# A change to a kernel

A Trainium2 kernel in Tile. Each change is traced through the code before it is run; then its result is given, and at the end why.

## The inputs

From the reference program:

~~~python
kernel_name = 'mk_cond_resid_d2_seqx_r2_5c0246'
~~~

The reference program's inputs, by name, type and shape:

~~~text
x: float32 [64, 128, 512]
cond_1024: float32 [64, 512]
L0_cond_W_f: float32 [512, 512]
L0_cond_b_f: float32 [512]
L0_cond_W_i: float32 [512, 512]
L0_cond_b_i: float32 [512]
L0_cond_W_h: float32 [512, 512]
L0_cond_b_h: float32 [512]
L1_cond_W_z: float32 [512, 512]
L1_cond_U_z: float32 [512, 512]
L1_cond_C_z: float32 [512, 512]
L1_cond_b_z: float32 [512]
L1_cond_W_r: float32 [512, 512]
L1_cond_U_r: float32 [512, 512]
L1_cond_C_r: float32 [512, 512]
L1_cond_b_r: float32 [512]
L1_cond_W: float32 [512, 512]
L1_cond_U: float32 [512, 512]
L1_cond_C: float32 [512, 512]
L1_cond_b: float32 [512]
~~~

## The kernel

This version passes the check below. Lines that stand in the diff are not repeated here, as marked.

~~~python
import itertools
from contextlib import ExitStack
import concourse.bass as bass
import concourse.tile as tile
from concourse import mybir
from concourse.masks import make_identity
from concourse._compat import with_exitstack
F32 = mybir.dt.float32
AF = mybir.ActivationFunctionType
ALU = mybir.AluOpType
PSUM = bass.MemoryType.PSUM
P = 128
@with_exitstack
def kernel_body(
    ctx: ExitStack,
    tc: tile.TileContext,
    x: bass.AP,
    cond: bass.AP,
    W_f: bass.AP,
    b_f: bass.AP,
    W_i: bass.AP,
    b_i: bass.AP,
    W_h: bass.AP,
    b_h: bass.AP,
    W_z: bass.AP,
    U_z: bass.AP,
    C_z: bass.AP,
    b_z: bass.AP,
    W_r: bass.AP,
    U_r: bass.AP,
    C_r: bass.AP,
    b_r: bass.AP,
    W: bass.AP,
    U: bass.AP,
    C_h: bass.AP,
    b: bass.AP,
    out: bass.AP,
):
    nc = tc.nc
    B, S, D = x.shape
    K = D // P
    GB = 4
    NG = B // GB
    NT = GB * S
    TB = P // GB
    S1 = S + 1
    NP = GB * S1 + 1
# ... lines 48 to 54 stand in the diff
    work = ctx.enter_context(tc.tile_pool(name="work", bufs=1))
    psum = ctx.enter_context(tc.tile_pool(name="psum", bufs=2, space=PSUM))
    def pin(instruction):
        return tc.keep_in_program_order(instruction)
    dram = ctx.enter_context(
        tc.tile_pool(name="dram", bufs=1, space=bass.MemoryType.DRAM)
    )
    x2d = [dram.tile([NG // 2, K, P, NT], F32, name=f"x2d{s}") for s in range(2)]
    w_rows = wpool.tile([P, K, 3, D], F32, tag="wa", name="w_rows")
    def load_w_rows(c, n):
        nc.sync.dma_start(w_rows[:, c, n, :], (W_f, W_i, W_h)[n][c * P : (c + 1) * P, :])
    x_rows = {}
    def load_x(g, tb, tag="x", bufs=2):
        rows = work.tile([P, D], F32, tag=tag, bufs=bufs, name=f"x_{g}_{tb}")
        nc.sync.dma_start(
            rows,
            x[g * GB : (g + 1) * GB, tb * TB : (tb + 1) * TB, :].rearrange("b t d -> t b d"),
        )
# ... lines 73 to 79 stand in the diff
    load_w_rows(0, 1)
    load_w_rows(0, 2)
    cond_sb = work.tile([B, D], F32, tag="x", bufs=2, name="cond_sb")
    nc.sync.dma_start(cond_sb, cond)
    for c in range(1, K):
        for n in range(3):
            load_w_rows(c, n)
    zeros = const.tile([P, SB], F32, name="zeros")
    nc.gpsimd.memset(zeros, 0.0)
    ident = const.tile([P, P], F32, name="ident")
    make_identity(nc, ident)
    warm = const.tile([1, 1], F32, name="warm")
    nc.gpsimd.memset(warm, 0.0)
    pin(nc.scalar.activation(warm, warm, AF.Sigmoid))
    fs = [const.tile([P, NP], F32, name=f"f{n}") for n in range(2)]
    is_ = [const.tile([P, NP], F32, name=f"i{n}") for n in range(2)]
    border = const.tile([P, NP], F32, name="border")
    first = const.tile([P, NP], F32, name="first")
    for t in (fs[0], is_[0], border):
        nc.gpsimd.memset(t, 0.0)
    for t in (fs[1], is_[1], first):
        nc.vector.memset(t, 0.0)
    idle = psum.tile([P, NT], F32, tag="p1", name="idle")
    for n in (NT, P):
        pin(nc.tensor.matmul(idle[:SB, :n], lhsT=zeros, rhs=fs[1][:, :n], start=True, stop=True))
    nc.gpsimd.memset(border[:, 0:NP:S1], 1.0)
    def by_batch(t):
        return t[:, 1:NP].rearrange("p (b t) -> p b t", t=S1)[:, :, :S]
    def transposed(dst, rows, n=P, m=K, copy=nc.scalar.copy):
        tp = psum.tile([P, m, n], F32, tag="tp", name="tp")
        for k in range(m):
            pin(nc.tensor.transpose(tp[:, k, :], rows[:, k * P : (k + 1) * P], ident[:n, :n]))
        pin(copy(dst, tp))
    def tie(instruction, to):
        tc.add_manual_dep(
            instruction.ins,
            to.ins.name,
            mybir.DependencyInfo(mybir.DependencyClass.Sync, mybir.DependencyReason.DATA),
            reason="order",
        )
    W0 = wpool.tile([P, K, 3, K, P], F32, tag="wb", name="W0")
    xT = {}
    def w0_transposed(c, n, copy=nc.scalar.copy):
        transposed(W0[:, c, n], w_rows[:, c, n, :], copy=copy)
    def x_transposed(g, tb, copy=nc.scalar.copy):
        if tb == 0:
            xT[g] = work.tile([P, K, NT], F32, tag="xt", bufs=2, name=f"xT_{g}")
        transposed(xT[g][:, :, tb * P : (tb + 1) * P], x_rows.pop((g, tb)), copy=copy)
    biasT = const.tile([P, 1, 3 * K], F32, name="biasT")
    condT = const.tile([P, K, B], F32, name="condT")
    hidden = {}
    def gate(g, c, n):
        p = psum.tile([P, NT], F32, tag=f"p{n}", name=f"p{n}_{g}_{c}")
        blocks = [slice(0, NT)]
        if (g, c, n) == (0, 0, 0):
            copies = (nc.vector.tensor_copy, nc.scalar.copy)
            blocks = [slice(tb * P, (tb + 1) * P) for tb in range(K)]
            w0_transposed(0, 0)
            for tb in range(2):
                x_transposed(0, tb, copy=copies[tb % 2])
        for tb, tokens in enumerate(blocks):
            for k in range(K):
                pin(
                    nc.tensor.matmul(
                        p[:, tokens],
                        lhsT=W0[:, c, n, k, :],
                        rhs=xT[g][:, k, tokens],
                        start=(k == 0),
                        stop=(k == K - 1),
                    )
                )
            if len(blocks) > 1 and tb + 2 < K:
                x_transposed(0, tb + 2, copy=copies[tb % 2])
            elif len(blocks) > 1 and tb + 2 == K:
                transposed(biasT, bias0, n=3 * K, m=1)
                w0_transposed(0, 1)
        return p.rearrange("p (t b) -> p b t", b=GB)
    def add_hidden(g, c, x2=None, ts=slice(0, S)):
        if x2 is None:
            x2 = work.tile([P, NT], F32, tag="x2", bufs=3, name=f"x2_{g}_{c}")
        added = pin(
            nc.gpsimd.tensor_tensor(
                x2.rearrange("p (t b) -> p t b", b=GB)[:, ts],
                xT[g][:, c, :].rearrange("p (t b) -> p t b", b=GB)[:, ts],
                by_batch(hidden[g, c]).rearrange("p b t -> p t b")[:, ts],
                ALU.add,
            )
        )
# ... lines 168 to 176 stand in the diff
        return pin(nc.gpsimd.tensor_tensor(h, i, h, ALU.add))
    def chunk_products(g, c):
        f, i = fs[c % 2], is_[c % 2]
        fb, ib = by_batch(f), by_batch(i)
        p = gate(g, c, 0)
        pin(nc.scalar.activation(fb, p, AF.Sigmoid, bias=biasT[:, 0, c : c + 1]))
        if g == 0 and c == 0:
            w0_transposed(0, 2)
        elif g == 0 and c + 1 < K:
            w0_transposed(c + 1, 0)
        p = gate(g, c, 1)
        pin(nc.scalar.activation(ib, p, AF.Sigmoid, bias=biasT[:, 0, K + c : K + c + 1]))
        if g == 0 and c == 0:
            transposed(condT, cond_sb, n=B)
            w0_transposed(1, 0)
        elif g == 0 and c + 1 < K:
            w0_transposed(c + 1, 1)
        if g + 1 < NG:
            for tb in ((), (0,), (1, 2), (3,))[c]:
                x_transposed(g + 1, tb)
        p = gate(g, c, 2)
        if g == 0 and c + 1 < K:
# ... lines 199 to 208 stand in the diff
        beside = [
            pin(
                nc.gpsimd.tensor_copy(
                    first[:, 0 : NP - 1 : S1], condT[:, c, g * GB : (g + 1) * GB]
                )
            )
# ... lines 215 to 223 stand in the diff
            pin(nc.vector.tensor_tensor(f, f, h, ALU.mult))
            fb = by_batch(f)
            pin(nc.scalar.activation(fb, fb, AF.Copy, bias=EPS))
            pin(nc.vector.tensor_tensor(i, i, h, ALU.mult))
        if between:
            between(normed)
        else:
            normed()
    def chunk_new(g, c, p):
        f, i = fs[c % 2], is_[c % 2]
        bias = biasT[:, 0, 2 * K + c : 2 * K + c + 1]
        ib = by_batch(i)
        pin(nc.vector.scalar_tensor_tensor(ib, p, bias, ib, ALU.add, ALU.mult))
        pin(nc.vector.tensor_tensor_scan(i, i, f, 0.0, ALU.add, ALU.mult))
    def chunk_retained(g, c):
        f, i, h = fs[c % 2], is_[c % 2], hidden[g, c]
        pin(
            nc.vector.tensor_tensor_scan(
                h[:, ::-1], f[:, ::-1], border[:, ::-1], 0.0, ALU.mult, ALU.add
            )
        )
        pin(nc.vector.tensor_tensor(i[:, : NP - 1], i[:, : NP - 1], h[:, 1:], ALU.mult))
# ... lines 246 to 298 stand in the diff
                pin(
                    nc.tensor.matmul(
                        p[q * SB : (q + 1) * SB],
                        lhsT=lhsT(k),
                        rhs=part(wk, q),
                        start=(start and k == 0),
                        stop=(stop and k == len(w) - 1),
# ... lines 306 to 524 stand in the diff
            elif t == S - 2:
                ts = slice(t - 2, t + 1)
            elif t % 4 == 3:
                ts = slice(t - 3, t + 1)
            else:
# ... lines 530 to 539 stand in the diff
            if g + 1 < NG and c == 0:
                load_x(g + 1, 0)
                load_x(g + 1, 1)
            p = chunk_products(g, c)
            if g + 1 < NG and 0 < c < K - 1:
                load_x(g + 1, c + 1)
# ... lines 546 to 556 stand in the diff
        if g == 0:
# ... lines 558 to 583 stand in the diff
        st0.x_products(2)
# ... lines 585 to 628 stand in the diff
    "L1_cond_W_z", "L1_cond_U_z", "L1_cond_C_z", "L1_cond_b_z",
    "L1_cond_W_r", "L1_cond_U_r", "L1_cond_C_r", "L1_cond_b_r",
    "L1_cond_W", "L1_cond_U", "L1_cond_C", "L1_cond_b",
]
_OUTS = [((64, 128, 512), "float32")]
def kernel(**inputs):
    import numpy as _np
    import concourse.bacc as _bacc
    import concourse.tile as _tile
    from concourse import mybir as _mybir
    from concourse.bass_utils import run_bass_kernel_spmd as _run
    nc = _bacc.Bacc("TRN2", target_bir_lowering=False, num_devices=1)
    arrays, args = {}, []
    for name in _INS:
        a = _np.ascontiguousarray(inputs[name])
        arrays[f"in_{name}_dram"] = a
        args.append(nc.dram_tensor(f"in_{name}_dram", a.shape, _mybir.dt.from_np(a.dtype), kind="ExternalInput").ap())
    for i, (shape, dtype) in enumerate(_OUTS):
        dt = _mybir.dt.from_np(_np.dtype(dtype))
        args.append(nc.dram_tensor(f"out_{i}_dram", shape, dt, kind="ExternalOutput").ap())
    with _tile.TileContext(nc) as tc:
        kernel_body(tc, *args)
    r = _run(nc, [arrays], core_ids=[0])
    got = tuple(r.results[0][f"out_{i}_dram"] for i in range(len(_OUTS)))
    return got[0]
~~~

## The check

Each version is built for the chip and then run in the instruction-level simulator with its race detector on. The run must end, and the outputs must be finite and agree with the reference within bounds. A version can fail by a data race, a semaphore race, a deadlock, NaN or inf, wrong values, a read of memory that it has not written, or a refusal by the build. The simulator fills memory that was never written with NaN and refuses most reads of bytes that still belong to an earlier tile. Tile gives a tile its slot at its first write; tiles of one tag take their slots in the order in which the code first writes them, while other ready work may be reordered; a deadlock over slots is found when the kernel is built.

## Change 1, to the kernel above

~~~diff
--- before.py
+++ after.py
@@ -48,7 +48,6 @@
     Q = 4
     C = P // Q
     SB = B // 2
-    HP = P // 2
     EPS = 1e-8
     const = ctx.enter_context(tc.tile_pool(name="const", bufs=1))
     wpool = ctx.enter_context(tc.tile_pool(name="wpool", bufs=1))
@@ -73,7 +72,7 @@
         x_rows[g, tb] = rows
     load_w_rows(0, 0)
     for tb in range(K):
-        load_x(0, tb, tag="h", bufs=5)
+        load_x(0, tb, tag="h", bufs=4)
     bias0 = const.tile([3 * K, P], F32, name="bias0")
     for n, v in enumerate((b_f, b_i, b_h)):
         nc.scalar.dma_start(bias0[n * K : (n + 1) * K, :], v.rearrange("(c p) -> c p", p=P))
@@ -168,9 +167,12 @@
         if ts.stop == S:
             nc.sync.dma_start(x2d[g // (NG // 2)][g % (NG // 2), c], x2)
         if g == NG - 1 and ts.start == 0:
-            pin(nc.scalar.copy(streams[1].windows[0][:, c, NG // 2 - 1], x2[:, : TW * GB]))
+            for j in range(K):
+                nc.sync.dma_start(
+                    windows[0, 1][j][c * C : (c + 1) * C, NG - 1], x2[j * C : (j + 1) * C, : TW * GB]
+                )
         return added
-    def sums(g, c, ts=None):
+    def sums_of_chunk(g, c, ts=None):
         h, i = hidden[g, c], is_[c % 2]
         if ts is not None:
             h, i = by_batch(h)[:, :, ts], by_batch(i)[:, :, ts]
@@ -199,10 +201,9 @@
             for n in range(1 if c == 0 else 2, 3):
                 w0_transposed(c + 1, n)
         return p
-    spare = []
     def chunk_norm(g, c, between=None):
         f, i = fs[c % 2], is_[c % 2]
-        h = work.tile([P, NP], F32, tag="h", bufs=5, name=f"h_{g}_{c}")
+        h = work.tile([P, NP], F32, tag="h", bufs=4, name=f"h_{g}_{c}")
         hidden[g, c] = h
         total = pin(nc.vector.scalar_tensor_tensor(h, f, EPS, i, ALU.add, ALU.add))
         pin(nc.vector.reciprocal(h, h))
@@ -215,9 +216,7 @@
         ]
         if g > 0 or c > 0:
             before = (g, c - 1) if c else (g - 1, K - 1)
-            beside += [sums(*before), add_hidden(*before)]
-        if spare:
-            beside.append(spare.pop(0)())
+            beside += [sums_of_chunk(*before), add_hidden(*before)]
         for instruction in beside:
             tie(instruction, total)
         def normed():
@@ -246,53 +245,41 @@
     def chunk_initial(g, c):
         h = hidden[g, c]
         pin(nc.vector.tensor_tensor_scan(h, fs[c % 2], first, 0.0, ALU.mult, ALU.add))
-    GATES = range(3)
-    def load_weights(name, ws, tag):
+    def load_weights(name, ws, tag, by_part=True):
         t = wpool.tile([P, K, 3, D], F32, tag=tag, name=name)
         for n, w in enumerate(ws):
-            nc.sync.dma_start(t[:, :, n, :], w.rearrange("(k p) e -> p k e", p=P))
+            if by_part:
+                for j in range(K):
+                    nc.sync.dma_start(
+                        t[:, j, n, :], w.rearrange("(q j c) e -> j q c e", q=Q, c=C)[j]
+                    )
+            else:
+                nc.sync.dma_start(t[:, :, n, :], w.rearrange("(k p) e -> p k e", p=P))
         return t
     def part(w, q):
-        return w.rearrange("p g (j q c) -> p g j q c", q=Q, c=C)[:, :, :, q, :]
+        return w[:, :, q * P : (q + 1) * P]
+    bias1 = const.tile([P, 3, P], F32, name="bias1")
     def conditioning():
-        bias1 = const.tile([P, 3, P], F32, name="bias1")
         for n, b_ in enumerate((b_r, b_z, b)):
             for q in range(Q):
-                rows = b_.rearrange("(j q c) -> q j c", q=Q, c=C)[q]
                 nc.sync.dma_start(
-                    bias1[q * SB : (q + 1) * SB, n].rearrange("p (j c) -> p j c", c=C),
-                    rows.partition_broadcast(SB),
-                )
-        cw = load_weights("cw", (C_r, C_z, C_h), "wa")
-        ps = [psum.tile([P, 3, P], F32, tag="tp", name=f"pv{s}") for s in range(2)]
-        for s in range(2):
-            for k in range(K):
-                for j in range(K):
-                    for q in range(Q):
-                        pin(
-                            nc.tensor.matmul(
-                                ps[s][q * SB : (q + 1) * SB, :, j * C : (j + 1) * C],
-                                lhsT=condT[:, k, s * SB : (s + 1) * SB],
-                                rhs=part(cw[:, k], q)[:, :, j],
-                                start=(k == 0 and j == 0),
-                                stop=(k == K - 1),
-                                skip_group_check=True,
-                            )
-                        )
+                    bias1[q * SB : (q + 1) * SB, n],
+                    b_[q * P : (q + 1) * P].partition_broadcast(SB),
+                )
+        cw = load_weights("cw", (C_r, C_z, C_h), "wa", by_part=False)
         vs = []
         for s in range(2):
+            p = psum.tile([P, 3, P], F32, tag="tp", name=f"pv{s}")
+            matmuls(p, lambda k: condT[:, k, s * SB : (s + 1) * SB], [cw[:, k] for k in range(K)])
             whole = const.tile([P, 3, P], F32, name=f"whole_v{s}")
-            pin(nc.vector.tensor_tensor(whole, ps[s], bias1, ALU.add))
-            v = const.tile([P, 2, 3, HP], F32, name=f"v{s}")
-            halves = whole.rearrange("p g (n e) -> p n g e", n=2)
-            pin(nc.scalar.copy(v[:, 0], halves[:, 0]))
-            pin(nc.vector.tensor_tensor(v[:, 1], halves[:, 1], halves[:, 0], ALU.subtract))
-            vs.append((whole, v))
+            pin(nc.vector.tensor_tensor(whole, p, bias1, ALU.add))
+            vs.append(whole)
         return vs
-    RZ, HH = slice(0, 2), slice(2, 3)
-    TW = 16
+    TW = 8
+    NX = S // TW
     HC = K // 2
-    out_parts = out.rearrange("b t (j q c) -> q b t j c", q=Q, c=C)
+    TH = TW // 2
+    out_parts = out.rearrange("b t (q e) -> q b t e", q=Q)
     def matmuls(p, lhsT, w, start=True, stop=True):
         for k, wk in enumerate(w):
             for q in range(Q):
@@ -306,219 +293,339 @@
                         skip_group_check=True,
                     )
                 )
-    def winograd_weights():
+    def differences(b1, b2, t):
+        (b11, b12), (b21, b22) = b1, b2
+        t1, t2, t3, t4 = t
+        return [(t1, b12, b11), (t2, b22, t1), (t3, b22, b12), (t4, b21, t2)]
+    def outer_weights():
         (b11, b12), (b21, b22) = (
             [[w_x[:, i * HC + k, :, n * 2 * P :][:, :, : 2 * P] for k in range(HC)] for n in range(2)]
             for i in range(2)
         )
         t = wpool.tile([P, 4, HC, 3, 2 * P], F32, tag="wc", name="w_t")
         t1, t2, t3, t4 = ([t[:, n, k] for k in range(HC)] for n in range(4))
-        differences = []
-        for k in range(HC):
-            differences += [
-                (t1[k], b12[k], b11[k]),
-                (t2[k], b22[k], t1[k]),
-                (t3[k], b22[k], b12[k]),
-                (t4[k], b21[k], t2[k]),
+        ds = [
+            d
+            for k in range(HC)
+            for d in differences((b11[k], b12[k]), (b21[k], b22[k]), [t[:, n, k] for n in range(4)])
+        ]
+        return (b11, b21, b22, t1, t2, t3, t4), ds
+    OPERANDS = (
+        (("x", 0, 0), 0), (("x", 0, 1), 1), (("s", 1), 4), (("s", 0), 3), (("s", 3), 2),
+        (("s", 2), 5), (("x", 1, 1), 6),
+    )
+    inner_weights = {}
+    def quarters(n):
+        w_ = w_products[OPERANDS[n][1]]
+        return [[w_[k][:, :, j * P : (j + 1) * P] for j in range(2)] for k in range(HC)]
+    def inner_differences(n, t):
+        inner_weights[n] = t
+        return differences(*quarters(n), t)
+    def subtracts(ds, n):
+        for dst, a, b_ in itertools.islice(ds, n):
+            pin(nc.vector.tensor_tensor(dst, a, b_, ALU.subtract))
+    windows = {}
+    x4 = {}
+    def load_window(w, s=None, groups=None):
+        first_, n = (0, NG) if s is None else (s * NG // 2, groups or NG // 2)
+        windows[w, s] = []
+        for j in range(K):
+            t = work.tile([P, NG, TW * GB], F32, tag="xw", bufs=3, name=f"xw{w}_{s}_{j}")
+            windows[w, s].append(t)
+            for s_ in range(2):
+                a, b_ = max(first_, s_ * NG // 2), min(first_ + n, (s_ + 1) * NG // 2)
+                if a >= b_:
+                    continue
+                for q in range(Q):
+                    nc.sync.dma_start(
+                        t[q * C : (q + 1) * C, a:b_],
+                        x2d[s_][
+                            a - s_ * NG // 2 : b_ - s_ * NG // 2, q, j * C : (j + 1) * C,
+                            w * TW * GB : (w + 1) * TW * GB,
+                        ].rearrange("g c n -> c g n"),
+                    )
+    def gathers(w, s=None):
+        groups = slice(0, NG) if s is None else slice(s * NG // 2, (s + 1) * NG // 2)
+        for h in (2 * w, 2 * w + 1):
+            if h not in x4:
+                x4[h] = work.tile([P, K, TH, B], F32, tag="x4", bufs=5, name=f"x4_{h}")
+        for j in range(K):
+            rows = windows[w, s][j].rearrange("p g (t b) -> p t g b", b=GB)
+            for i in range(2):
+                dst = x4[2 * w + i][:, j].rearrange("p t (g b) -> p t g b", b=GB)
+                yield lambda dst=dst, rows=rows, i=i: pin(
+                    nc.scalar.copy(dst[:, :, groups], rows[:, i * TH : (i + 1) * TH, groups])
+                )
+    def x_of(st, t):
+        return x4[t // TH][:, :, t % TH, st.batches]
+    banks = {}
+    class Outer:
+        def __init__(self, group, n):
+            self.group, self.n = group, n
+            self.number = 7 * (group - 1) + n
+            self.left = OPERANDS[n][0]
+            self.copied = 0
+        def a(self, m, k):
+            if self.left[0] == "s":
+                return sums[self.left[1]][:, k, m]
+            _, i, j = self.left
+            return x4[2 * self.group + i].rearrange("p k (m s) b -> p k m (s b)", m=2)[:, j * HC + k, m]
+        def s(self, n):
+            self.need(n)
+            return inner_sums[self.number % 2][:, n]
+        def need(self, n):
+            while (self.number, n) not in taken:
+                assert take_sums(1)
+        def free(self, block):
+            while (block in unread):
+                read(1)
+        def product(self, bank, a, w_, start=False):
+            pin(
+                nc.tensor.matmul(
+                    banks[bank], lhsT=a, rhs=w_, start=start, stop=True, skip_group_check=True
+                )
+            )
+        def continued(self, to, of):
+            def copy():
+                self.free(to)
+                pin(nc.scalar.copy(banks[to], banks[of]))
+                self.copied += 1
+                if to == (1, 1):
+                    to_read.append((self, to))
+                    unread.add(to)
+            to_copy.append(copy)
+        def shared(self):
+            def copy():
+                commons.append(commons.pop(0))
+                self.common = commons[-1]
+                pin(nc.scalar.copy(self.common, banks["s"]))
+                shared_to_copy.remove(copy)
+            shared_to_copy.append(copy)
+        def ends(self, block):
+            to_read.append((self, block))
+            unread.add(block)
+        def products(self):
+            n, t = self.n, inner_weights[self.n]
+            w_ = quarters(n)
+            def p1():
+                self.free((0, 0))
+                state["begun"] = self.number
+                if self.left[0] == "s":
+                    self.need(0)
+                self.product((0, 0), self.a(0, 0), w_[0][0], start=True)
+                self.continued((0, 1), (0, 0))
+            def p2():
+                while shared_to_copy:
+                    shared_to_copy[0]()
+                self.product("s", self.s(0), t[0], start=True)
+                self.shared()
+            def p3():
+                assert self.copied == 1
+                self.product((0, 1), self.s(1), t[1])
+                self.continued((1, 0), (0, 1))
+            def p4():
+                self.product((0, 0), self.a(0, 1), w_[1][0])
+                self.ends((0, 0))
+            def p5():
+                assert self.copied == 2
+                self.product((1, 0), self.s(2), t[2])
+                self.continued((1, 1), (1, 0))
+            def p6():
+                self.product((0, 1), self.s(3), w_[1][1])
+                self.ends((0, 1))
+            def p7():
+                assert self.copied == 3
+                self.product((1, 0), self.a(1, 1), t[3])
+                self.ends((1, 0))
+            return [(p1, True), (p2, False), (p3, True), (p4, False), (p5, True), (p6, False), (p7, True)]
+        def read(self, block):
+            (m, j), n, r = block, self.n, banks[block]
+            unread.discard(block)
+            if j == 1 or block == (1, 1):
+                if not hasattr(self, "common"):
+                    shared_to_copy[0]()
+                pin(nc.vector.tensor_tensor(r, r, self.common, ALU.add))
+            u, s5, c = (acc[:, i, m, j] for i in range(3))
+            v1, v21 = v_x[:, j], v_x[:, 2 + j]
+            dst, other = ((u, v1), (c, u), (u, u), (s5, v21), (c, s5), (u, u), (u, u))[n]
+            pin(nc.vector.tensor_tensor(dst, r, other, ALU.add))
+            if n == 1:
+                self.store(c, 0, m, j)
+            elif n == 4:
+                pin(nc.gpsimd.tensor_tensor(c, c, u, ALU.add))
+                self.store(c, 0, m, 2 + j)
+            elif n == 5:
+                pin(nc.gpsimd.tensor_tensor(s5, s5, u, ALU.add))
+                self.store(s5, 1, m, 2 + j)
+            elif n == 6:
+                self.store(u, 1, m, j)
+        def store(self, block, i, m, q):
+            t = TH * i + 2 * m
+            stored.update((TW * self.group + t_, q) for t_ in (t, t + 1))
+            nc.sync.dma_start(
+                shares_d[self.group % len(shares_d)][t : t + 2, :, q].rearrange("t s b e -> (t s) b e"),
+                block.rearrange("p g e -> p (g e)"),
+            )
+    to_copy, shared_to_copy = [], []
+    to_read, unread = [], set()
+    sums_to_take, taken = [], set()
+    stored = set()
+    state = {"begun": -1, "placed": 0}
+    def copies():
+        while to_copy:
+            to_copy.pop(0)()
+    def read(n):
+        for _ in range(min(n, len(to_read))):
+            o, block = to_read.pop(0)
+            o.read(block)
+    def sum_tasks(group):
+        x_ = [[x4[2 * group + i][:, j * HC : (j + 1) * HC].rearrange("p k t b -> p k (t b)") for j in range(2)] for i in range(2)]
+        s_ = [t.rearrange("p k m e -> p k (m e)") for t in sums]
+        base = 7 * (group - 1)
+        def inner(n):
+            o = Outer(group, n)
+            (a11, a12), (a21, a22) = [[o.a(m, k) for k in range(2)] for m in range(2)]
+            t = [inner_sums[o.number % 2][:, i] for i in range(4)]
+            return [
+                (o.number - 1, (o.number, i), d)
+                for i, d in enumerate(wsums(a11, a12, a21, a22, t))
             ]
-        return (b11, b21, b22, t1, t2, t3, t4), iter(differences)
-    banks = []
-    def product_psum():
-        if banks:
-            return banks.pop()
-        n = product_psum.n = product_psum.n + 1
-        p = psum.tile([P, 2, 3, HP], F32, tag=("p1", "p2", "tp")[n % 3], name=f"m{n}")
-        banks.append(p[:, 1])
-        return p[:, 0]
-    product_psum.n = 0
-    to_fill = []
-    to_read = []
-    def fill(n):
-        n = min(n, len(to_fill))
-        for _ in range(n):
-            unit, reads = to_fill.pop(0)
-            unit()
-            to_read.extend(reads)
+        def wsums(a11, a12, a21, a22, t):
+            t1, t2, t3, t4 = t
+            return [
+                (t1, a21, a22, ALU.add),
+                (t2, t1, a11, ALU.subtract),
+                (t3, a11, a21, ALU.subtract),
+                (t4, a12, t2, ALU.subtract),
+            ]
+        outer = [
+            (base - 1, ("s", group, i), d)
+            for i, d in enumerate(wsums(x_[0][0], x_[0][1], x_[1][0], x_[1][1], s_))
+        ]
+        third = [(base + 3, *outer[2][1:])]
+        return (
+            inner(0) + outer[:2] + inner(1) + outer[3:] + inner(2) + inner(3) + third
+            + inner(4) + inner(5) + inner(6)
+        )
+    def take_sums(n):
+        for m in range(n):
+            if not sums_to_take or sums_to_take[0][0] > state["begun"]:
+                return m
+            _, name, a = sums_to_take.pop(0)
+            pin(nc.gpsimd.tensor_tensor(*a))
+            taken.add(name)
         return n
-    def idle_products(n):
-        if n:
-            p = product_psum()
-            for _ in range(n):
-                matmuls(p, lambda _: zeros, w_products[0][:1])
-    def read_all():
-        while to_read:
-            to_read.pop(0)()
+    ahead = []
+    def place(target):
+        chained = set()
+        while state["placed"] < target and ahead:
+            o, f, chain = ahead[0]
+            if chain and o in chained:
+                break
+            ahead.pop(0)
+            f()
+            if chain:
+                chained.add(o)
+            state["placed"] += 1
+    def direct(st, t):
+        return t < (12 if st.s == 0 else 8)
     class Stream:
         def __init__(self, s):
             self.s = s
-            self.whole_v, self.v = vs[s]
+            self.whole_v = vs[s]
             self.batches = slice(s * SB, (s + 1) * SB)
             self.h = self.hT = None
             self.g = psum.tile([P, 3, P], F32, tag="p0", name=f"g{s}")
             self.rz = fs[s][:, : 4 * P].rearrange("p (n e) -> p n e", e=P)
-            self.x4 = [const.tile([P, 4, P], F32, name=f"x4_{s}_{n}") for n in range(2)]
-            self.s4 = [const.tile([P, 4, 2, HP], F32, name=f"s4_{s}_{n}") for n in range(2)]
-            self.windows = {}
-        def take_scratch(self, scratch):
-            n = 6 * P
-            self.xz = [
-                scratch[:, m * n : (m + 1) * n].rearrange("p (t g e) -> p t g e", t=2, g=3)
-                for m in range(2)
-            ]
-            self.sums = scratch[:, 2 * n : 3 * n].rearrange("p (n g e) -> p n g e", n=4, g=3)
-        def load_window(self, w, groups=NG // 2):
-            t = work.tile([P, K, NG // 2, TW * GB], F32, tag="xw", bufs=4, name=f"xw{self.s}_{w}")
-            self.windows[w] = t
-            for k in range(K):
-                nc.sync.dma_start(
-                    t[:, k, :groups],
-                    x2d[self.s][:groups, k, :, w * TW * GB : (w + 1) * TW * GB].rearrange(
-                        "g p n -> p g n"
-                    ),
-                )
-        def gather(self, n):
-            for instruction in self.gather_parts(n):
-                instruction()
-        def gather_parts(self, n):
-            t = 4 * n
-            rows = self.windows[t // TW].rearrange("p k g (t b) -> p t (k g) b", b=GB)
-            x4, s4 = self.x4[n % 2], self.s4[n % 2]
-            pin(
-                nc.scalar.copy(
-                    x4.rearrange("p t (m b) -> p t m b", b=GB), rows[:, t % TW : t % TW + 4]
-                )
-            )
-            blocks = x4.rearrange("p (m t) (i e) -> p t i m e", t=2, i=2)
-            a11, a12, a21, a22 = (blocks[:, t_, i] for t_ in range(2) for i in range(2))
-            s1, s2, s3, s4_ = (s4[:, m] for m in range(4))
-            return [
-                lambda a=a: pin(nc.gpsimd.tensor_tensor(*a))
-                for a in (
-                    (s1, a21, a22, ALU.add),
-                    (s2, s1, a11, ALU.subtract),
-                    (s3, a11, a21, ALU.subtract),
-                    (s4_, a12, s2, ALU.subtract),
-                )
-            ]
-        def queue_pair(self, m):
-            n, pair = m // 2, m % 2
-            x4, s4 = self.x4[n % 2], self.s4[n % 2]
-            c1, c2 = (
-                [self.xz[m % 2][:, t, :, i * HP : (i + 1) * HP] for i in range(2)] for t in range(2)
-            )
-            u, s5, w, u3 = (self.sums[:, i] for i in range(4))
-            v1, v21 = self.v[:, 0], self.v[:, 1]
-            b11, b21, b22, t1, t2, t3, t4 = w_products
-            def block(t, i):
-                return x4[:, 2 * pair + t, i * HP : (i + 1) * HP]
-            def add(dst, p, other):
-                return lambda: pin(nc.vector.tensor_tensor(dst, p, other, ALU.add))
-            def add_beside(dst, a, b_):
-                return lambda: pin(nc.gpsimd.tensor_tensor(dst, a, b_, ALU.add))
-            def product(a, w_, reads):
-                p = []
-                def unit(k):
-                    if k == 0:
-                        p.append(product_psum())
-                    matmuls(
-                        p[0], lambda _: a[:, k * SB : (k + 1) * SB], w_[k : k + 1],
-                        start=(k == 0), stop=(k == HC - 1),
-                    )
-                for k in range(HC):
-                    last = k == HC - 1
-                    to_fill.append(
-                        (
-                            (lambda k=k: unit(k)),
-                            [lambda: [f() for f in reads(p[0])]] if last else [],
-                        )
-                    )
-            product(block(0, 0), b11, lambda p: [add(u, p, v1)])
-            product(block(0, 1), b21, lambda p: [add(c1[0], p, u)])
-            product(s4[:, 1, pair], t2, lambda p: [add(u, p, u)])
-            product(s4[:, 0, pair], t1, lambda p: [add(s5, p, v21)])
-            product(s4[:, 3, pair], b22, lambda p: [add(w, p, s5), add_beside(c1[1], w, u)])
-            product(s4[:, 2, pair], t3, lambda p: [add(u3, p, u), add_beside(c2[1], u3, s5)])
-            product(block(1, 1), t4, lambda p: [add(c2[0], p, u3)])
-        def put_share(self, t):
-            pin(nc.scalar.copy(self.g, self.xz[t // 2 % 2][:, t % 2]))
+            self.share = None
+        def load_share(self, t):
+            assert all((t, q) in stored for q in range(Q)), (self.s, t)
+            self.share = work.tile([P, 3 * P], F32, tag="xz", bufs=3, name=f"xz{self.s}_{t}")
+            rows = shares_d[t // TW % len(shares_d)][t % TW, self.s]
+            nc.sync.dma_start(self.share, rows.rearrange("q b e -> (q b) e"))
+        def put_share(self):
+            pin(nc.scalar.copy(self.g, self.share.rearrange("p (g e) -> p g e", e=P)))
         def put_v(self):
             pin(nc.scalar.copy(self.g, self.whole_v))
         def x_products(self, t):
-            x_ = self.x4[t // 4 % 2][:, t % 4]
+            x_ = x_of(self, t)
             matmuls(
-                self.g,
-                lambda k: x_[:, k * SB : (k + 1) * SB],
-                [w_x[:, k] for k in range(K)],
-                start=False,
-                stop=False,
+                self.g, lambda k: x_[:, k], [w_x[:, k] for k in range(K)], start=False, stop=False
             )
-        def step(self, t, n_fill=7, idle=(0, 0), share=True, filler=None, between=None):
-            rz, rh, rhT = self.rz[:, 0:2], self.rz[:, 2], self.rz[:, 3]
-            r, z = self.rz[:, 0], self.rz[:, 1]
-            reads = to_read[:]
-            to_read.clear()
-            def read(n):
-                for _ in range(min(n, len(reads))):
-                    reads.pop(0)()
+        def step(self, t, filler=None, between=None, targets=(0, 0)):
+            r, z, rh, rhT = (self.rz[:, n] for n in range(4))
             h_, hT_, g = self.h, self.hT, self.g
+            def of_state(n, xT_):
+                matmuls(
+                    g[:, n : n + 1],
+                    lambda k: xT_[:, k * SB : (k + 1) * SB],
+                    [w_s[:, k, n : n + 1] for k in range(K)],
+                    start=False,
+                )
+            copies()
+            if t + 1 < S and not direct(self, t + 1):
+                self.load_share(t + 1)
             if t == 0:
-                pin(nc.scalar.activation(rz, g[:, RZ], AF.Sigmoid))
+                pin(nc.scalar.activation(z, g[:, 1], AF.Sigmoid))
             else:
-                matmuls(
-                    g[:, RZ],
-                    lambda k: hT_[:, k * SB : (k + 1) * SB],
-                    [w_s[:, k, RZ] for k in range(K)],
-                    start=False,
-                )
-                pin(nc.scalar.activation(rz, g[:, RZ], AF.Sigmoid))
-                read(1)
+                of_state(0, hT_)
+                of_state(1, hT_)
+                pin(nc.scalar.activation(r, g[:, 0], AF.Sigmoid))
                 pin(nc.vector.tensor_tensor(rh, r, h_, ALU.mult))
                 pin(nc.vector.transpose(rhT, rh))
+                pin(nc.scalar.activation(z, g[:, 1], AF.Sigmoid))
                 pin(nc.gpsimd.tensor_scalar(r, z, -1.0, 1.0, ALU.mult, ALU.add))
                 pin(nc.gpsimd.tensor_tensor(r, r, h_, ALU.mult))
+            while shared_to_copy:
+                shared_to_copy[0]()
+            take_sums(3)
+            read(len(to_read))
+            while deferred:
+                deferred.pop(0)()
             if filler:
                 filler()
-            fill(n_fill)
-            idle_products(idle[0])
+            place(targets[0])
+            if between:
+                between()
+            tile_ = work.tile([P, 3, P], F32, tag="h", bufs=4, name=f"h{self.s}_{t}")
+            h, hT, hh = (tile_[:, n] for n in range(3))
             if t % 4 == 0:
                 self.o = work.tile([P, 4, P], F32, tag="x", bufs=2, name=f"o{self.s}_{t}")
             o = self.o[:, t % 4]
-            pin(nc.vector.transpose(o, self.x4[t // 4 % 2][:, t % 4]))
-            read(len(reads) - 1)
-            if between:
-                between()
-            tile_ = work.tile([P, 3, P], F32, tag="h", bufs=5, name=f"h{self.s}_{t}")
-            h, hT, hh = (tile_[:, n] for n in range(3))
+            if t == S - 1:
+                pin(nc.gpsimd.tensor_copy(h.rearrange("p (k b) -> p k b", b=SB), x_of(self, t)))
+                pin(nc.vector.transpose(o, h))
+                pin(nc.gpsimd.tensor_tensor(o, o, r, ALU.add))
             if t > 0:
-                matmuls(
-                    g[:, HH],
-                    lambda k: rhT[:, k * SB : (k + 1) * SB],
-                    [w_s[:, k, HH] for k in range(K)],
-                    start=False,
-                )
-                idle_products(idle[1])
+                of_state(2, rhT)
+            copies()
+            place(targets[1])
             pin(nc.scalar.activation(hh, g[:, 2], AF.Tanh))
-            read(1)
-            if share and t + 1 < S:
-                self.put_share(t + 1)
+            if t + 1 < S and not direct(self, t + 1):
+                self.put_share()
             if t == 0:
                 pin(nc.vector.tensor_tensor(h, hh, z, ALU.mult))
             else:
                 pin(nc.vector.tensor_tensor(hh, hh, z, ALU.mult))
                 if t == S - 1:
-                    pin(nc.gpsimd.tensor_tensor(o, o, r, ALU.add))
                     pin(nc.vector.tensor_tensor(o, hh, o, ALU.add))
                     self.store(t)
                     return
                 pin(nc.vector.tensor_tensor(h, hh, r, ALU.add))
             self.h, self.hT = h, hT
             pin(nc.vector.transpose(hT, h))
-            pin(nc.gpsimd.tensor_tensor(o, o, h, ALU.add))
-            self.store(t)
-            if t % 4 == 0 and t + 8 <= S and (t > 0 or self.s == 1):
-                self.gather(t // 4 + 1)
-            if t % TW == 4 and t + TW < S:
-                self.load_window(t // TW + 1)
+            pin(
+                nc.gpsimd.tensor_tensor(
+                    hh.rearrange("p (k b) -> p k b", b=SB),
+                    hT.rearrange("p (k b) -> p k b", b=SB),
+                    x_of(self, t),
+                    ALU.add,
+                )
+            )
+            def output():
+                pin(nc.vector.transpose(o, hh))
+                self.store(t)
+            deferred.append(output)
         def store(self, t):
             if t == S - 1:
                 ts = slice(t, S)
@@ -530,10 +637,12 @@
                 return
             for q in range(Q):
                 queue = nc.scalar if t == S - 1 and q % 2 else nc.sync
-                rows = self.o[q * SB : (q + 1) * SB, ts.start % 4 : (ts.stop - 1) % 4 + 1]
                 queue.dma_start(
-                    out_parts[q, self.batches, ts], rows.rearrange("b t (j c) -> b t j c", c=C)
-                )
+                    out_parts[q, self.batches, ts],
+                    self.o[q * SB : (q + 1) * SB, ts.start % 4 : (ts.stop - 1) % 4 + 1],
+                )
+    deferred = []
+    shares_d = [dram.tile([TW, 2, Q, SB, 3 * P], F32, name=f"shares{n}") for n in range(4)]
     for g in range(NG):
         for c in range(K):
             last = g == NG - 1 and c == K - 1
@@ -546,11 +655,10 @@
             if last:
                 break
             chunk_norm(g, c)
-            if g >= 3:
-                for dst, a, b_ in itertools.islice(sums_of_weights, 1):
-                    pin(nc.vector.tensor_tensor(dst, a, b_, ALU.subtract))
+            if g >= 3 and c % 2 == 0:
+                subtracts(early_differences, 1)
             if g == NG - 1 and c == 0:
-                streams[1].load_window(0, NG // 2 - 1)
+                load_window(0, 1, NG // 2 - 1)
             chunk_new(g, c, p)
             chunk_retained(g, c)
             chunk_initial(g, c)
@@ -558,26 +666,32 @@
             vs = conditioning()
             w_x = load_weights("w_x", (W_r, W_z, W), "wa")
             w_s = load_weights("w_s", (U_r, U_z, U), "wu")
-            w_products, sums_of_weights = winograd_weights()
+            w_inner = wpool.tile([P, 12, 3, P], F32, tag="wi", name="w_inner")
+            w_products, outer_differences = outer_weights()
+            early = [n for n in range(7) if OPERANDS[n][1] < 3]
+            early_differences = iter(
+                outer_differences
+                + [
+                    d
+                    for m, n in enumerate(early)
+                    for d in inner_differences(n, [w_inner[:, 4 * m + i] for i in range(4)])
+                ]
+            )
         if g == NG - 5:
             streams = [Stream(s) for s in range(2)]
-            streams[0].load_window(0)
+            load_window(0, 0)
         if g == NG - 4:
-            streams[0].gather(0)
-        if g == NG - 3:
-            spare += streams[0].gather_parts(1)
+            for gather in gathers(0, 0):
+                gather()
     st0, st1 = streams
-    flat = W0.rearrange("p c n k e -> p (c n k e)")
-    for st in streams:
-        st.take_scratch(flat[:, st.s * 18 * P :])
     g0, g1 = st0.g, st1.g
-    for place in (g0, g1):
-        matmuls(place, lambda _: zeros, [w_s[:, 0]], stop=False)
-        st0.g = place
+    for place_ in (g0, g1):
+        matmuls(place_, lambda _: zeros, [w_s[:, 0]], stop=False)
+        st0.g = place_
         st0.put_v()
-        st0.x_products(0 if place is g0 else 1)
+        st0.x_products(0 if place_ is g0 else 1)
     st0.g = g0
-    st0.step(0, n_fill=0, share=False)
+    st0.step(0)
     st0.put_v()
     def x_of_step_2():
         st0.g = g0
@@ -585,44 +699,106 @@
         st0.g = g1
     def step_1(rest):
         st0.g = g1
-        st0.step(1, n_fill=0, share=False, filler=x_of_step_2, between=rest)
+        st0.step(1, filler=x_of_step_2, between=rest)
         st0.g = g0
     chunk_norm(g, c, between=step_1)
     st1.put_v()
     chunk_new(g, c, p)
-    st0.queue_pair(2)
-    fill(7)
-    st0.step(2, share=False, between=lambda: chunk_retained(g, c))
+    st0.step(2, between=lambda: chunk_retained(g, c))
     st0.put_v()
     st0.x_products(3)
     chunk_initial(g, c)
     early, late = slice(0, TW), slice(TW, S)
     x2_last = work.tile([P, NT], F32, tag="x2", bufs=3, name="x2_last")
     for ts in (early, late):
-        sums(g, c, ts)
+        sums_of_chunk(g, c, ts)
         add_hidden(g, c, x2_last, ts)
         if ts is early:
-            st1.gather(0)
+            for gather in gathers(0, 1):
+                gather()
     st1.x_products(0)
+    flat = W0.rearrange("p c n k e -> p (c n k e)")
+    acc, v_x = (
+        flat[:, a : a + n * 12 * P].rearrange("p (n e) -> p n e", e=3 * P)
+        for a, n in ((0, 3), (36 * P, 1))
+    )
+    for st in streams:
+        for s_ in range(2):
+            for q in range(Q):
+                a = (2 * s_ + st.s) * SB
+                nc.sync.dma_start(v_x[a : a + SB, q], st.whole_v[q * SB : (q + 1) * SB].rearrange("p g e -> p (g e)"))
+    acc = acc.rearrange("p (i m j) (g e) -> p i m j g e", i=3, m=2, g=3)
+    v_x = v_x.rearrange("p q (g e) -> p q g e", g=3)
+    pin(nc.vector.tensor_tensor(v_x[:, 2:], v_x[:, 2:], v_x[:, :2], ALU.subtract))
+    load_window(1)
+    group_1 = gathers(1)
+    sums = [const.tile([P, HC, 2, P], F32, name=f"sum{n}") for n in (0, 1, 3)]
+    sums.insert(2, sums[1])
+    inner_sums = [const.tile([P, 4, P], F32, name=f"inner_sum{n}") for n in range(2)]
+    for block, tag in (((0, 0), "p1"), ((0, 1), "p1"), ((1, 0), "tp"), ((1, 1), "tp"), ("s", "p2")):
+        banks[block] = psum.tile([P, 3, P], F32, tag=tag, name=f"bank{block}".translate({ord(c_): None for c_ in "(), "}))
+    for block in ((0, 1), (1, 0), (1, 1)):
+        pin(nc.tensor.matmul(banks[block], lhsT=ident, rhs=w_s[:, 0, :, :P], start=True, stop=True))
+    rest = [n for n in range(7) if n not in inner_weights]
+    places = [t[:, : 3 * P].rearrange("p (g e) -> p g e", g=3) for t in (border, first, *is_)] + [bias1]
+    last_x2 = [work.tile([P, 3, P], F32, tag="x2", bufs=3, name=f"x2_{n}") for n in range(3)]
+    places.append(last_x2[0])
+    commons = last_x2[1:]
+    for n in range(2):
+        t = work.tile([P, 5, 3, P], F32, tag="xt", bufs=2, name=f"w_inner{n}")
+        places += [t[:, i] for i in range(5)]
+    late_differences = iter(
+        [d for m, n in enumerate(rest) for d in inner_differences(n, places[4 * m : 4 * m + 4])]
+    )
+    ahead.extend(
+        (o, f, chain)
+        for n in range(1, NX)
+        for o in [Outer(n, i) for i in range(7)]
+        for f, chain in o.products()
+    )
     LEAD = 2
+    GOALS = ((7, 0), (15, 35), (26, 84), (16 * (NX - 1) - 6, 7 * 7 * (NX - 1) - 14), (16 * (NX - 1) + 2, 7 * 7 * (NX - 1)))
+    def goal(x_):
+        for (a, n), (b_, m) in zip(GOALS, GOALS[1:]):
+            if x_ <= b_:
+                return -(-(n * (b_ - x_) + m * (x_ - a)) // (b_ - a))
+        return m
+    pending = []
+    to_gather = []
     for t in range(LEAD, S + LEAD):
-        near_end = t >= S - 3
-        n_fill = 4 if near_end else 7
-        if t == LEAD + 1:
-            st0.step(t, filler=lambda: st1.x_products(1))
-        elif LEAD < t < S:
-            st0.step(t, n_fill, idle=(0 if to_fill else 4, 0))
-        elif t >= S:
-            read_all()
-        st, ahead = (st1, t) if t % 2 == 0 else (st0, t + 3)
-        if t == S - 3:
-            st, ahead = st1, S - 2
-        if ahead < S and t != S - 2:
-            st.queue_pair(ahead // 2)
-        lone = t >= S - 1
-        st1.step(t - LEAD, n_fill, idle=(0 if to_fill else 4, 3 * lone), share=t >= LEAD + 1)
-        if t == LEAD:
-            st1.put_v()
+        for st in streams:
+            ts = t - LEAD * st.s
+            if ts >= S or (st.s, ts) == (0, LEAD):
+                continue
+            at = 2 * t + st.s
+            todo = pending[:]
+            pending.clear()
+            st.step(
+                ts,
+                filler=lambda: [f() for f in todo],
+                targets=(goal(at + 0.5), goal(at + 1)),
+            )
+            if at >= 5:
+                subtracts(late_differences, 3)
+            if direct(st, ts + 1):
+                st.put_v()
+                pending.append(lambda st=st, n=ts + 1: st.x_products(n))
+            w = (at + 22) // 16
+            if at % 16 == 10 and 2 <= w < NX:
+                load_window(w)
+            if at % 16 == 12 and 2 <= w < NX:
+                to_gather.extend(gathers(w))
+            if at == 6:
+                to_gather.extend(group_1)
+            if to_gather:
+                for gather in to_gather[:4] if at > 6 else to_gather:
+                    gather()
+                del to_gather[: 4 if at > 6 else 8]
+                if not to_gather:
+                    sums_to_take.extend(sum_tasks(w if at > 6 else 1))
+    while deferred:
+        deferred.pop(0)()
+    assert not ahead and not to_read and not to_copy and not shared_to_copy and not sums_to_take
 _INS = [
     "x", "cond_1024",
     "L0_cond_W_f", "L0_cond_b_f", "L0_cond_W_i", "L0_cond_b_i", "L0_cond_W_h", "L0_cond_b_h",
~~~

### Trace

1. Hunks in order.
- `HP` is removed.
- Tag `h` goes from bufs 5 to 4.
- `add_hidden` of the last group: an ACT copy into `streams[1].windows` becomes four DMAs into `windows[0, 1][j]`. `sums` is renamed `sums_of_chunk`.
- `spare` is removed.
- Weights load by part. `part`, `bias1` and `conditioning` use a new feature order. `TW` goes from 16 to 8.
- The pair products become a two-level scheme (`Outer`, `banks`, `inner_sums`, `sum_tasks`). New tags are `xw` (bufs 3), `x4` (bufs 5), `xz` (bufs 3) and `wi`, plus DRAM `shares`.
- `Stream.step` is rewritten with `deferred` outputs.
- The store uses the new output order.
- The main loop has different subtract and gather points.
- The tail sets up `acc`, `v_x`, the banks, the places and the goals, then runs the loop over `at`.

2. Numbers: B=64, S=128, D=512, K=Q=4, C=SB=32, NG=16, NT=512, NP=517, TW=8, NX=16, TH=4, HC=2.

3. Is the feature order consistent? The weights put feature q*128+j*32+c on partition q*32+c of part j. `load_window` reads `x2d[s_][g, q, j*C:...]` into partitions `q*C`, which is the same feature. A DVE transpose in 32x32 blocks turns h (partition q*32+b, column j*32+c) into the same layout. `cw` uses `by_part=False` and meets `condT` in plain order. This closes.

4. Space, in bytes per partition.
- const: 512+128+512+32, six tiles of 2080, 64, 1024, 1536, 3072, 6144 and 4096 give 29600.
- wpool: 4*24576+18432 = 116736.
- work: x 4096, h 4*2080=8320, xt 16384, x2 6144, xw 6144, x4 20480, xz 4608, in all 66176.
- The sum is 212512 against about 208 KiB, or about 212,800. It fits by about 300 bytes. PSUM has four tags of two banks, so eight banks.

5. Tag `h` with four slots: around `step_1` the live tiles are h_15_2, h0_0, h_15_3 and h0_1. h0_2 can take the slot of h_15_2 after `add_hidden(15, 2)`, or that of h0_0 after step 1 has run its deferred output. Later at most three are live. No fault here.

6. Tag `xw`. `load_window` loops `for j in range(K)` and takes `tag="xw", bufs=3`, so each window is four tiles over three slots. For window (0, 0), tile 3 gets its slot when tile 0 is released. The reads of tile 0 are `gathers(0, 0)` with j=0. They need only tile 0, and the loading DMAs are not pinned, so tile 3 loads after them. All four pass through in turn. The same holds for w=1 and for w=2 to 15.

7. Does window (0, 1) pass in the same way? It is loaded at g=15, c=0 with `load_window(0, 1, NG // 2 - 1)`, groups 8 to 14. Tiles 0, 1 and 2 take the three slots freed by window (0, 0). The first write of tile 3 is its loading DMA, which waits for the release of tile 0. Unlike the other windows, this one has more writers before its gathers: for each c of group 15,
`nc.sync.dma_start(windows[0, 1][j][c * C : (c + 1) * C, NG - 1], x2[j * C : (j + 1) * C, : TW * GB])`
runs for all four j.

8. Who supplies those x2? `chunk_norm(15, 1)` calls `add_hidden(15, 0)`, giving x2_15_0. `chunk_norm(15, 2)` gives x2_15_1 and `chunk_norm(15, 3)` gives x2_15_2. Chunk 3 uses `x2_last`, also `tag="x2", bufs=3`. That makes four tiles over three slots, with x2_last the fourth.

9. What releases x2_15_0? All its readers must be done, and one is the DMA with j=3 into tile 3 of window (0, 1). That DMA must follow the first write of tile 3, which needs an `xw` slot. x2_15_1 and x2_15_2 each have the same kind of j=3 reader, so none of the three slots can be released before tile 3 has storage.

10. What releases tile 0 of window (0, 1)? Its last reads are the two copies of `gathers(0, 1)` with j=0. In the code they follow `add_hidden(g, c, x2_last, early)`, whose DMA writes partitions 96 to 127 of group 15 in tile 0. The gather reads `rows[..., groups]` with groups 8 to 15 on all partitions, so it depends on that DMA. The DMA reads x2_last, so x2_last must have been written first.

11. The chain closes on itself. The first write of x2_last waits for a slot of `x2`. That slot waits for the j=3 DMA out of x2_15_0, which waits for tile 3 of window (0, 1). Tile 3 waits for tile 0 to be released, which waits for the j=0 gather. The gather waits for the DMA out of x2_last. Tiles 1 and 2 give no way out: they receive a slice of x2_last too and are gathered after it. Could reordering break the cycle? Every edge is a data dependency or a slot release, so no reordering helps. The old code had one `xw` tile per window with bufs 4, and its ACT copies into that tile waited for no second tile.

12. Product schedule. Per item, P1 is copied to (0, 1), then U2 to (1, 0), then U3 to (1, 1), with P5 in bank "s". `t4` is b21 minus t2, the negated Winograd term, and it is added, so the signs agree. `place` allows one chained product of an item per call and `copies()` stands between calls, so the `copied` asserts hold. The ident matmuls set the written bits of the three banks before ScalarE seeds them. Per the Trainium skill's PSUM page, ScalarE leaves those bits alone, so `start=False` adds to the seed.

13. Buffer reuse and shares. `sums[2]` aliases `sums[1]`, and the `third` task waits until item base+3 has begun, when the products of item 2 are all issued. The `load_share` of stream 1, t=8 comes at at=19, and item 4 is complete in the goals (35) at at=15. In group 15, t=120 is asked for at at=238 against 720 placed near at=234. The `stored` assert holds in both.

14. `x4` with five slots: at at=12, x4[5] needs x4[0], whose last reader was stream 1 at ts=3, at=11. At at=28, x4[7] needs x4[2], last used at at=27. Both are satisfied by earlier code.

15. Weighing: the arithmetic, PSUM handling and space close, the last narrowly. The cycle of steps 7 to 11 follows from `bufs=3` on `xw` and on `x2` on every schedule, and it should be met as the kernel is built. The forecast is a deadlock over slots between x2_last and the fourth tile of window (0, 1).

Verdict before the run: it deadlocks (chance of passing: 5 in 100).

### Result

The version deadlocked.

~~~text
DeadlockException: Deadlock detected!
Tile xw0_1_3_2898 (needed by I-2899, InstDMACopy from kernel.py::340) is waiting for a slot of tag 'xw' of pool 'work' (bufs=3); all of that tag's slots are held by xw0_1_0_2883, xw0_1_1_2888, xw0_1_2_2893.
Tile x2_last_3225 (needed by I-3227, InstTensorTensor from kernel.py::160) is waiting for a slot of tag 'x2' of pool 'work' (bufs=3); all of that tag's slots are held by x2_15_0_2930, x2_15_1_2967, x2_15_2_3054.
If the tiles on a line above must be live at the same time, raise bufs= for their tag or give some of them another tag.
  line 825, in kernel: with _tile.TileContext(nc) as tc:
~~~

## Why change 1 failed

Another version passed the same check. Against the failing version:

~~~diff
--- before.py
+++ after.py
@@ -73,7 +73,7 @@
     load_w_rows(0, 0)
     for tb in range(K):
         load_x(0, tb, tag="h", bufs=4)
-    bias0 = const.tile([3 * K, P], F32, name="bias0")
+    bias0 = work.tile([3 * K, P], F32, tag="xw", bufs=4, name="bias0")
     for n, v in enumerate((b_f, b_i, b_h)):
         nc.scalar.dma_start(bias0[n * K : (n + 1) * K, :], v.rearrange("(c p) -> c p", p=P))
     load_w_rows(0, 1)
@@ -330,7 +330,7 @@
         first_, n = (0, NG) if s is None else (s * NG // 2, groups or NG // 2)
         windows[w, s] = []
         for j in range(K):
-            t = work.tile([P, NG, TW * GB], F32, tag="xw", bufs=3, name=f"xw{w}_{s}_{j}")
+            t = work.tile([P, NG, TW * GB], F32, tag="xw", bufs=4, name=f"xw{w}_{s}_{j}")
             windows[w, s].append(t)
             for s_ in range(2):
                 a, b_ = max(first_, s_ * NG // 2), min(first_ + n, (s_ + 1) * NG // 2)
@@ -540,7 +540,7 @@
             self.share = None
         def load_share(self, t):
             assert all((t, q) in stored for q in range(Q)), (self.s, t)
-            self.share = work.tile([P, 3 * P], F32, tag="xz", bufs=3, name=f"xz{self.s}_{t}")
+            self.share = work.tile([P, 3 * P], F32, tag="xz", bufs=2, name=f"xz{self.s}_{t}")
             rows = shares_d[t // TW % len(shares_d)][t % TW, self.s]
             nc.sync.dma_start(self.share, rows.rearrange("q b e -> (q b) e"))
         def put_share(self):
~~~

The loss is a cycle over slots of two tags. `load_window` takes four tiles per window from `tag="xw", bufs=3`. For window (0, 1) the fourth, xw0_1_3, waits for its first write, the loading DMA, until one of xw0_1_0, xw0_1_1 or xw0_1_2 is released.

Those three are released only after `gathers(0, 1)`. The gathers read group 15, whose c=3 slice is written by the `add_hidden` DMA out of x2_last. So x2_last must exist first.

x2_last is the fourth tile of `tag="x2", bufs=3`. x2_15_0, x2_15_1 and x2_15_2 hold the slots. Each has, from the loop `for j in range(K)`, a j=3 DMA into `windows[0, 1][3]`, which has no slot yet. The message names exactly these tiles and holders.

The repair gives `xw` `bufs=4`, so all four tiles of the window live together and the j=3 DMAs can run. This removes the cycle itself. The other edits pay for it: the fourth slot costs 2048 bytes, `xz` at `bufs=2` returns 1536, and bias0, moved into an `xw` slot, returns 512. bias0 is last read by `transposed(biasT, bias0, n=3 * K, m=1)` in the first gate, long before a window loads.

The deciding rule, that a tile takes its slot at its first write, is from the stated check; the message confirms the cycle.

The trace in hindsight. The forecast was right. Steps 7 to 11 decided it, and the message names both waiting tiles and all six holders as traced.
Step 1 wrongly lists `xw` among the new tags: the old `load_window` already used `tag="xw", bufs=4`, as step 11 itself says; the change splits its windows into four tiles and lowers it to `bufs=3`.
Step 13 has one wrong number: "720 placed near at=234". The goal there is `7 * 7 * (NX - 1) - 14` = 735 - 14 = 721 at 16*15 - 6 = 234. That is exactly the 14*49 + 35 = 721 products that item 4 of group 15 needs; 720 would be one short.
The space total of step 4 recounts to 212512, and the build raised the deadlock instead of a lack of space. The exception comes from the `with _tile.TileContext(nc) as tc:` line, where scheduling is done after `kernel_body` has been traced, so the Python asserts on `copied` and `stored` in steps 12 and 13 did hold. No program of this version ran, so its result says nothing more of steps 12 to 14; the version that passed keeps the code they describe, except for `bufs=2` on `xz`.

To carry over. When one tile per window is split into several under a tag, count the tiles that must be live before the first reader of the window can run. If late writers fill all of them from tiles of a second small tag, follow the slot waits through both tags together.
